# A change to a kernel

A Trainium2 kernel in raw Bass. Each change is traced through the code before it is run; then its result is given, and at the end why.

## The inputs

From the reference program:

~~~python
kernel_name = 'mk_hybrid_d2_jaxref_r8_632e92'
~~~

The reference program's inputs, by name, type and shape:

~~~text
L0_attn_a_X: float32 [2, 1024, 256]
L0_attn_a_Wq: float32 [256, 512]
L0_attn_a_Wk: float32 [256, 256]
L0_attn_a_Wv: float32 [256, 256]
L0_attn_a_Wo: float32 [512, 256]
L0_attn_b_Wq: float32 [256, 256]
L0_attn_b_Wk: float32 [256, 64]
L0_attn_b_Wv: float32 [256, 64]
L0_attn_b_Wproj: float32 [256, 256]
L0_ffn_W1: float32 [512, 256]
L0_ffn_b1: float32 [512]
L0_ffn_W2: float32 [512, 512]
L0_ffn_b2: float32 [512]
L0_ffn_W3: float32 [256, 512]
L0_ffn_b3: float32 [256]
L1_attn_a_Wq: float32 [256, 512]
L1_attn_a_Wk: float32 [256, 128]
L1_attn_a_Wv: float32 [256, 64]
L1_attn_a_Wo: float32 [256, 256]
L1_attn_a_lq1: float32 [16, 16]
L1_attn_a_lq2: float32 [16, 16]
L1_attn_a_lk1: float32 [16, 16]
L1_attn_a_lk2: float32 [16, 16]
L1_attn_a_rms_w: float32 [16]
L1_attn_b_Wq: float32 [256, 256]
L1_attn_b_Wk: float32 [256, 256]
L1_attn_b_Wv: float32 [256, 256]
L1_attn_b_Wo: float32 [256, 256]
L1_attn_b_Wbeta: float32 [256, 16]
L1_attn_b_ln_w: float32 [16, 16]
L1_attn_b_ln_b: float32 [16, 16]
L1_attn_b_Wg1: float32 [256, 16]
L1_attn_b_Wg2: float32 [16, 256]
L1_attn_b_norm_w: float32 [256]
L1_ffn_gate_W_packed: int32 [2048, 128]
L1_ffn_gate_scales: float32 [2048, 8]
L1_ffn_up_W_packed: int32 [2048, 128]
L1_ffn_up_scales: float32 [2048, 8]
L1_ffn_down_W_packed: int32 [256, 1024]
L1_ffn_down_scales: float32 [256, 64]
~~~

## The kernel

This version passes the check below. Parts that the changes do not touch are left out, as marked.

~~~python
from contextlib import ExitStack
import concourse.bass as bass
import numpy as np
from concourse import mybir
F32 = mybir.dt.float32
BF16 = mybir.dt.bfloat16
F8 = mybir.dt.float8e4
F32R = mybir.dt.float32r
I32 = mybir.dt.int32
ALU = mybir.AluOpType
ACT = mybir.ActivationFunctionType
AX = mybir.AxisListType
ds = bass.ds
P = 128
B, T, C = 2, 1024, 256
TOK = B * T
TILES = TOK // P
BT = T // P
KC = C // P
QB = 512
NEG = -1.0e30
class Phase:
    def __init__(self, nc, tag):
        self.nc, self.tag, self.sems, self.stack = nc, tag, [], ExitStack()
# ... lines 25 to 37 left out
def load_and_constants(nc, m, x_d):
    ph = Phase(nc, "init")
    filled, made = ph.sem("filled"), ph.sem("made")
    with nc.Block() as block:
        @block.sync
        def _(sp):
            for q in range(4):
                b, t = q // 2, q % 2 * 4
                sp.dma_start(m.x[:, 4 * q:4 * q + 4, :],
                             x_d[b, t * P:(t + 4) * P, :].rearrange("(t p) c -> p t c", p=P)).then_inc(m.x_in[q], 16)
        @block.gpsimd
        def _(pool):
# ... lines 50 to 53 left out
            pool.memset(m.keep[:], 1.0).then_inc(filled, 1)
# ... lines 55 to 61 left out
            pool.affine_select(out=m.keep[:], in_=m.keep[:], compare_op=ALU.is_ge, fill=0.0, base=0,
                               pattern=[[1, P]], channel_multiplier=-1).then_inc(made, 1)
        @block.vector
        def _(dve):
            dve.wait_ge(made, 1)
# ... lines 67 to 73 stand in the diff
        self.rstd = ph.sb("n_rstd", [P, TILES])
        self.shift = ph.sb("n_shift", [P, TILES])
        self.eps = ph.sb("n_eps", [P, 1])
        self.xn = ph.sb("n_xn", [P, 2, 4, C])
        self.eps_set, self.stats, self.variance, self.root = ph.sem("n_eps_set"), ph.sem("n_stats"), ph.sem("n_variance"), ph.sem("n_root")
        self.inverse, self.shifted = ph.sem("n_inverse"), ph.sem("n_shifted")
        self.scaled_d, self.scaled_a, self.turned = ph.sem("n_scaled_d"), ph.sem("n_scaled_a"), ph.sem("n_turned")
        self.rounded, self.ready_d, self.ready_a = ph.sem("n_rounded"), ph.sem("n_ready_d"), ph.sem("n_ready_a")
# ... lines 82 to 88 stand in the diff
        dve.memset(self.eps[:], 1e-5).then_inc(self.eps_set, 1)
    def dve_statistics(self, dve, q):
        if self.x_in is not None:
            dve.wait_ge(self.x_in[q], 16)
        for t in range(4 * q, 4 * q + 4):
            dve.bn_stats(self.st[:, t, :], self.m.x[:, t, :]).then_inc(self.stats, 1)
        for t in range(4 * q, 4 * q + 4):
            dve.wait_ge(self.stats, t + 1)
            dve.bn_aggr(self.mv[:, t, :], self.st[:, t, :]).then_inc(self.variance, 1)
    def dve_scale(self, dve, q):
        rstd, mv, of = self.rstd, self.mv, self.quarter(q)
        dve.wait_ge(self.root, q + 1)
        dve.reciprocal(rstd[:, of], rstd[:, of]).then_inc(self.inverse, 1)
        dve.wait_ge(self.inverse, q + 1)
        dve.scalar_tensor_tensor(self.shift[:, of], mv[:, of, 0], -1.0, rstd[:, of], ALU.mult, ALU.mult).then_inc(self.shifted, 1)
        if q >= 2:
            dve.wait_ge(self.turned, 2 * (q - 1))
        for k in (0, 1):
            t = 4 * q + k
            dve.tensor_scalar(self.xn[:, q % 2, k, :], self.m.x[:, t, :], mv[:, t, 0:1], rstd[:, t:t + 1],
                              ALU.subtract, ALU.mult).then_inc(self.scaled_d, 1)
    def act_root(self, act, q):
        if q == 0:
            act.wait_ge(self.eps_set, 1)
        act.wait_ge(self.variance, 4 * q + 4)
        act.activation(self.rstd[:, self.quarter(q)], self.mv[:, self.quarter(q), 1], ACT.Sqrt, bias=self.eps[:]).then_inc(self.root, 1)
    def act_scale(self, act, q):
        act.wait_ge(self.shifted, q + 1)
        if q >= 2:
            act.wait_ge(self.turned, 2 * (q - 1))
        for k in (2, 3):
            t = 4 * q + k
            act.activation(self.xn[:, q % 2, k, :], self.m.x[:, t, :], ACT.Identity, bias=self.shift[:, t:t + 1],
                           scale=self.rstd[:, t:t + 1]).then_inc(self.scaled_a, 1)
    def pe_turn(self, pe, q):
        if q >= 2:
            pe.wait_ge(self.ready_d, (2 if self.high is not None else 1) * (q - 1))
            if self.high is None:
                pe.wait_ge(self.ready_a, q - 1)
        for c in range(KC):
            for t in range(4):
                if c == 0 and t == 0:
                    pe.wait_ge(self.scaled_d, 2 * q + 2)
                if c == 0 and t == 2:
                    pe.wait_ge(self.scaled_a, 2 * q + 2)
                xn = self.xn[:, q % 2, t, :]
                last = pe.transpose(self.m.ps[:, self.bank(q, c), t * P:(t + 1) * P],
                                    xn[:, c::2] if self.interleave else xn[:, c * P:(c + 1) * P], self.m.ident[:])
            last.then_inc(self.turned, 1)
    def act_high(self, act, q):
        for c in range(KC):
            act.wait_ge(self.turned, 2 * q + c + 1)
            act.copy(self.high[:, c, self.cols(q)], self.m.ps[:, self.bank(q, c), :]).then_inc(self.rounded, 1)
    def dve_low(self, dve, q):
        for c in range(KC):
            dve.wait_ge(self.rounded, 2 * q + c + 1)
            dve.tensor_tensor(self.low[:, c, self.cols(q)], self.m.ps[:, self.bank(q, c), :],
                              self.high[:, c, self.cols(q)], ALU.subtract).then_inc(self.ready_d, 1)
    def act_keep(self, act, q):
        act.wait_ge(self.turned, 2 * q + 1)
        act.copy(self.keep[:, 0, self.cols(q)], self.m.ps[:, self.bank(q, 0), :]).then_inc(self.ready_a, 1)
    def dve_keep(self, dve, q):
        dve.wait_ge(self.turned, 2 * q + 2)
        dve.tensor_copy(self.keep[:, 1, self.cols(q)], self.m.ps[:, self.bank(q, 1), :]).then_inc(self.ready_d, 1)
def project_rope(nc, m, tag, w_d, tiles, wv_d, kv, hd, vpad, cos_d, sin_d, scr, v_sb, first, two=False, x_loads=None, x_in=None):
    ph = Phase(nc, tag)
    PB = 4
    w = ph.sb("w", [P, KC, 2 * tiles * P])
    wv = ph.sb("wv", [P, KC, kv * hd])
    cos = ph.sb("cos", [P, T])
    sin = ph.sb("sin", [P, T])
    loaded, table_in, wv_in = ph.sem("loaded"), ph.sem("table_in"), ph.sem("wv_in")
    def loads(sp):
# ... lines 162 to 164 left out
        sp.dma_start(wv[:], wv_d.rearrange("(k p) n -> p k n", p=P)).then_inc(wv_in, 16)
    if x_loads is not None:
        ph.take_over(x_loads)
    norm = Norm(nc, m, ph, keep=m.xnT, x_in=x_in)
# ... lines 169 to 171 left out
    rest = ph.sb("rest", [P, 2, QB])
    parts = ph.sb("parts", [P, PB, 2, QB], F32R) if two else ph.sb("parts", [P, PB, 3, QB], BF16)
    product, turned, summed = ph.sem("product"), ph.sem("turned"), ph.sem("summed")
    high, low1, mid, low2 = ph.sem("high"), ph.sem("low1"), ph.sem("mid"), ph.sem("low2")
# ... lines 176 to 181 stand in the diff
        @block.sync
        def _(sp):
            loads(sp)
            for n, (mt, tb) in enumerate(items):
# ... lines 186 to 191 left out
                if n >= half:
                    for k in range((n - half) * share, min((n - half + 1) * share, first.count)):
                        first.load(sp, k)
# ... lines 195 to 197 left out
        def _(pe):
            norm.pe_turn(pe, 0)
            norm.pe_turn(pe, 1)
            pe.wait_ge(loaded, 16)
            for n, (mt, tb) in enumerate(items):
                if mt == 0:
                    if 1 <= tb and tb + 1 < TOK // QB:
                        norm.pe_turn(pe, tb + 1)
                    pe.wait_ge(norm.ready_d, tb + 1)
                    pe.wait_ge(norm.ready_a, tb + 1)
                if n >= 2:
                    pe.wait_ge(turned, 2 * (n - 1))
                for s in range(2):
                    for k in range(KC):
                        col = (s * tiles + mt) * P
# ... lines 213 to 226 stand in the diff
                mt, tb = items[n]
                at, a = (tb * QB) % T, n % 2
                dve.wait_ge(product, n + 1)
                dve.tensor_tensor(tc[:, a, :], m.ps[:, 2 * a, :], cos[:, at:at + QB], ALU.mult).then_inc(turned, 1)
                dve.tensor_tensor(ts[:, a, :], m.ps[:, 2 * a + 1, :], sin[:, at:at + QB], ALU.mult).then_inc(turned, 1)
            def add(n):
                a = n % 2
                dve.wait_ge(turned, 2 * n + 2)
                if n >= 2:
                    dve.wait_ge(high, n - 1)
                    if two:
                        dve.wait_ge(low2, n - 1)
                dve.tensor_tensor(r[:, a, :], tc[:, a, :], ts[:, a, :], ALU.add).then_inc(summed, 1)
            def remainder(n):
                a = n % 2
                dve.wait_ge(high, n + 1)
# ... lines 243 to 246 left out
            if vpad > hd:
                dve.memset(v_sb[:], 1.0).then_inc(padded, 1)
            norm.dve_set(dve)
            norm.dve_statistics(dve, 0)
            norm.dve_statistics(dve, 1)
            norm.dve_scale(dve, 0)
            norm.dve_scale(dve, 1)
            norm.dve_keep(dve, 0)
            norm.dve_statistics(dve, 2)
            norm.dve_keep(dve, 1)
            norm.dve_scale(dve, 2)
            norm.dve_statistics(dve, 3)
            norm.dve_scale(dve, 3)
            dve.wait_ge(table_in, 32)
            for n in range(len(items)):
                if n in (tiles, 2 * tiles):
                    norm.dve_keep(dve, n // tiles + 1)
# ... lines 264 to 266 left out
                add(n)
# ... lines 268 to 270 left out
        def _(pool):
            for n in range(len(items)):
                a = n % 2
                if two:
                    pool.wait_ge(high, n + 1)
# ... lines 276 to 282 left out
        def _(act):
            def first_part(n):
                a = n % 2
                act.wait_ge(summed, n + 1)
# ... lines 287 to 292 stand in the diff
            norm.act_root(act, 0)
            norm.act_root(act, 1)
            norm.act_scale(act, 0)
            norm.act_scale(act, 1)
            norm.act_keep(act, 0)
            norm.act_root(act, 2)
            norm.act_keep(act, 1)
            norm.act_scale(act, 2)
            norm.act_root(act, 3)
            norm.act_scale(act, 3)
            for n in range(len(items)):
                if n in (tiles, 2 * tiles):
                    norm.act_keep(act, n // tiles + 1)
# ... lines 306 to 319 stand in the diff
Q_TWO, K_TWO = (0, 0, 1), (0, 1, 0)
HG = 4
GB = 16 // HG
# ... lines 323 to 345 left out
class FirstGroup:
    def __init__(self, nc, tag, scr, wo_d, hd, kv_in_group, q_rows, plain):
        ph = self.ph = Phase(nc, tag)
        self.q_parts, self.k_parts = (Q_PARTS, K_PARTS) if plain else (Q_TWO, K_TWO)
        self.kind = BF16 if plain else F32R
        self.per = len(self.q_parts)
        rows, aug = self.per * hd, 3 if plain else 0
        self.raw = (lambda tile: tile) if plain else (lambda tile: tile.bitcast(F32))
        self.wo = ph.sb("wo", [P, GB, C])
        self.q_st = ph.sb("q_st", [rows + aug, 2, HG, T], self.kind)
        self.k_st = ph.sb("k_st", [rows + aug, 2, kv_in_group, T], self.kind)
        self.wo_loaded, self.staged = ph.sem("wo_loaded"), [ph.sem("staged0"), ph.sem("staged1")]
        if plain:
            self.q_row = ph.sb("q_row", [rows, 2, HG, T], BF16)
            self.k_row = ph.sb("k_row", [rows, 2, T], BF16)
            self.row_staged = [ph.sem("row_staged0"), ph.sem("row_staged1")]
        self.count = self.per + (7 if plain else 1)
        self.scr, self.wo_d, self.hd, self.kv_in_group, self.q_rows, self.plain = scr, wo_d, hd, kv_in_group, q_rows, plain
    def heads(self, part, first, count, g):
        b = g // GB
        return self.scr[part, first * self.hd:(first + count) * self.hd, b * T:(b + 1) * T].rearrange("(h d) t -> d h t", d=self.hd)
    def stage_part(self, sp, g, n):
        j, par, row = g % GB, g % 2, slice(n * self.hd, (n + 1) * self.hd)
# ... lines 369 to 373 left out
    def stage_row_part(self, sp, g, n):
        b, j, par, row = g // GB, g % GB, g % 2, slice(n * self.hd, (n + 1) * self.hd)
        sp.dma_start(self.q_row[row, par, :, :], self.heads(Q_PARTS[n], j * HG, HG, g)).then_inc(self.row_staged[par], 16)
        k0 = self.q_rows + j * self.hd
        sp.dma_start(self.k_row[row, par, :],
                     self.scr[K_PARTS[n], k0:k0 + self.hd, b * T:(b + 1) * T]).then_inc(self.row_staged[par], 16)
# ... lines 380 to 387 left out
def attention(nc, m, tag, v_sb, first, scale, softcap, ffn_weights=None):
    ph = Phase(nc, tag)
    ph.take_over(first.ph)
    plain, hd, kv_in_group, per = first.plain, first.hd, first.kv_in_group, first.per
# ... lines 392 to 422 left out
    steps = [(qb, kt) for qb in range(T // QB) for kt in range((qb + 1) * QB // P)]
# ... lines 424 to 441 left out
    with nc.Block() as block:
        @block.sync
        def _(sp):
# ... lines 445 to 449 left out
            for g in range(B * GB):
# ... lines 451 to 456 left out
                if ffn_weights is not None:
                    if g >= 2:
                        sp.wait_ge(w_split, g - 1)
                    w_d, row, width = ffn_weights[g]
                    sp.dma_start(w_st[:, g % 2, :].rearrange("p (k n) -> p k n", n=width),
                                 w_d[row:row + P * 512 // width, :].rearrange("(k p) n -> p k n", p=P)).then_inc(w_in[g % 2], 16)
# ... lines 463 to 572 left out
        def _(act):
# ... lines 574 to 593 left out
            def copy_raw(i, u):
                g, par, s, qb, *_ = place(u)
                if s in ends:
                    wait(act, weighed, i, PER, u + 1)
                    wait(act, y_scaled, i, 2 * NQ, g * NQ + qb)
                    act.copy(y_raw[:], m.ps[:, 4, :]).then_inc(raw_copied, 1)
# ... lines 600 to 604 left out
        def _(pool):
# ... lines 606 to 622 left out
            else:
# ... lines 624 to 631 left out
                def split_weights(i, u):
# ... lines 633 to 635 left out
                    high, low = (t[:, ds(i * 2 + g, 1), :].rearrange("p a n -> p (a n)") for t in m.ffn_split)
                    pool.wait_ge(w_in[par], i * 16 + (g // 2 + 1) * 16)
                    pool.tensor_copy(high, w_st[:, par, :]).then_inc(w_rounded, 1)
                    wait(pool, w_rounded, i, 2, g + 1)
                    pool.tensor_tensor(low, w_st[:, par, :], high, ALU.subtract).then_inc(w_split, 1)
                pipelined(pool, [(1, mask), (0, split_weights)], PER, ITERS)
        @block.vector
        def _(dve):
# ... lines 644 to 674 left out
            def accrue(i, u):
# ... lines 676 to 683 left out
                else:
                    wait(dve, accrued, i, PER, u)
                    dve.tensor_tensor(total, total, tile, ALU.add).then_inc(accrued, 1)
# ... lines 687 to 719 left out
            def add(half):
                def run(i, u):
# ... lines 722 to 727 left out
                    dve.tensor_tensor(rows_x, rows_x, m.ps[:, 7 if plain else 6 + half, :]
                                      .rearrange("p (t c) -> p t c", c=C), ALU.add).then_inc(o_added, 1)
                return run
            if plain:
                pipelined(dve, [(0, maxima), (18, invert(0, 4)), (18, invert(1, 4)), (19, invert(2, 4)), (19, invert(3, 4)),
                                (19, normalise(4)), (20, add(0)), (21, add(1)), (0, join_maxima), (2, split_maxima)],
                          PER, ITERS, lead=24)
            else:
                pipelined(dve, [(3, accrue), (3, read_y), (4, read_z), (4, invert(0, 4)), (5, invert(1, 4)), (6, invert(2, 4)),
                                (6, invert(3, 4)), (6, normalise(4)), (7, add(0)), (8, add(1))], PER, ITERS, lead=12)
# ... lines 738 to 746 left out
def relu_ffn(nc, m, tag, w1_d, b1_d, w2_d, b2_d, w3_d, b3_d, fp4, chunks):
    ph = Phase(nc, tag)
    H = 512
    HT = H // P
    WCOLS = (KC + HT) * H + HT * C
    w_high, w_low = (t[:].rearrange("p a n -> p (a n)") for t in m.ffn_split)
    W1, W2, W3 = 0, KC * H, (KC + HT) * H
    x_high = ph.sb("x_high", [P, KC, TOK], F32R)
    x_low = ph.sb("x_low", [P, KC, TOK], F32R)
    b1 = ph.sb("b1", [P, HT])
    b2 = ph.sb("b2", [P, HT])
    b3 = ph.sb("b3", [P, C])
    loaded = ph.sem("loaded")
    def loads(sp):
        sp.dma_start(b1[:], b1_d).then_inc(loaded, 16)
        sp.dma_start(b2[:], b2_d).then_inc(loaded, 16)
        sp.dma_start(b3[:], b3_d.partition_broadcast(P)).then_inc(loaded, 16)
        cols = slice(chunks[0] * C, (chunks[-1] + 1) * C)
# ... lines 765 to 769 left out
    bits = ph.sb("bits", [P, 2, 3, C], I32)
    code = ph.sb("code", [P, 3, C], I32)
    weight = ph.sb("weight", [P, 2, 3, C])
# ... lines 773 to 779 stand in the diff
        raw = packed[:, :, c * C:(c + 1) * C]
        if step == 0:
            dve.wait_ge(p_loaded, 32)
# ... lines 783 to 785 left out
        elif k == 1:
            dve.tensor_scalar(bits[:, 1], raw, 0 if odd else 4, 0x80, ALU.logical_shift_left,
                              ALU.bitwise_and).then_inc(cracked, 1)
        elif k == 2:
# ... lines 790 to 798 left out
    def keep_high(act, p):
# ... lines 800 to 802 left out
        act.copy(split[:, p % 2, 0], weight[:, p % 2]).then_inc(part_high, 1)
# ... lines 804 to 807 left out
    h1_high = ph.sb("h1_high", [P, HT, QB], F32R)
    h1_low = ph.sb("h1_low", [P, HT, QB], F32R)
    h2_high = ph.sb("h2_high", [P, HT, QB], F32R)
    h2_low = ph.sb("h2_low", [P, HT, QB], F32R)
    b3_added = ph.sem("b3_added")
    p1, p2, p3 = ph.sem("p1"), ph.sem("p2"), ph.sem("p3")
    high1, high2, whole, lowered, added = (ph.sem("high1"), ph.sem("high2"), ph.sem("whole"),
                                       ph.sem("lowered"), ph.sem("added"))
    NB = TOK // QB
    with nc.Block() as block:
# ... lines 818 to 829 stand in the diff
            loads(sp)
            for p, (c, odd) in enumerate(parts):
                sp.wait_ge(part_low, p + 1)
                sp.dma_start(fp4["split"][chunks[c]][:, :, :, odd, :].rearrange("p s w n -> p (s w) n"),
# ... lines 834 to 837 left out
        def _(pe):
            def three(out, left, right, lhs, rhs, k, K):
                (l_high, l_low), (r_high, r_low) = left, right
                pe.matmul(out, lhs(l_high), rhs(r_high), start=(k == 0), stop=False)
                pe.matmul(out, lhs(l_high), rhs(r_low), start=False, stop=False)
                return pe.matmul(out, lhs(l_low), rhs(r_high), start=False, stop=(k == K - 1))
            def first(i):
                if i > 0:
# ... lines 846 to 853 stand in the diff
                                     lambda t: t[:, k, i * QB:(i + 1) * QB], k, KC)
                    last.then_inc(p1, 1)
# ... lines 856 to 862 stand in the diff
                        last = three(m.ps[:, 4 + o, :], (w_high, w_low), (h1_high, h1_low),
                                     lambda t: t[:, W2 + k * H + o * P:W2 + k * H + (o + 1) * P],
                                     lambda t: t[:, k, :], k, HT)
# ... lines 866 to 898 stand in the diff
                act.wait_ge(product, HT * i + o + 1)
                act.activation(high[:, o, :], m.ps[:, j, :], ACT.Relu, bias=bias[:, o:o + 1]).then_inc(highed, 1)
                if n >= 2:
                    act.wait_ge(lowered, n - 1)
                act.activation(h[:, n % 2, :], m.ps[:, j, :], ACT.Relu, bias=bias[:, o:o + 1]).then_inc(whole, 1)
                if n >= 8 and n % 4 == 0:
                    keep_high(act, n // 4 - 2)
            for i in range(NB):
                if i > 0:
# ... lines 908 to 919 stand in the diff
        def _(dve):
            def remainder(i, j, high, low, highed):
                o, n = j % HT, 2 * HT * i + j
                dve.wait_ge(whole, n + 1)
                dve.wait_ge(highed, HT * i + o + 1)
                dve.tensor_tensor(low[:, o, :], h[:, n % 2, :], high[:, o, :], ALU.subtract).then_inc(lowered, 1)
                if n >= 2:
                    crack(dve, n - 2)
            def add(i):
# ... lines 929 to 959 stand in the diff
def gated_ffn(nc, m, a, tag):
    ph = Phase(nc, tag)
    NT, NB = MLP // P, TOK // QB
    steps = [(i, n) for i in range(NB) for n in range(NT)]
    w_in = [ph.sem(f"w_in{c}") for c in range(MLP // C)]
    w = ph.sb("w", [P, MLP // C, 2, 3, 2, C], F32R)
    x_high = ph.sb("x_high", [P, KC, TOK], F32R)
    x_low = ph.sb("x_low", [P, KC, TOK], F32R)
# ... lines 968 to 974 stand in the diff
    it_low = ph.sb("it_low", [P, 2, QB], F32R)
    gate, up, gelued, gated = ph.sem("gate"), ph.sem("up"), ph.sem("gelued"), ph.sem("gated")
    high, low, down, added = ph.sem("high"), ph.sem("low"), ph.sem("down"), ph.sem("added")
    with nc.Block() as block:
# ... lines 979 to 982 left out
        def _(pe):
            def first(s):
                i, n = steps[s]
                if n == 0:
                    pe.wait_ge(norm.ready_d, KC * (i + 1))
                if i == 0 and n % 2 == 0:
                    pe.wait_ge(w_in[n // 2], 16)
                cols, tok = slice((n % 2) * P, (n % 2 + 1) * P), slice(i * QB, (i + 1) * QB)
                for part, bank, done, free in ((0, 0, gate, gelued), (1, 2, up, gated)):
                    if s >= 2:
                        pe.wait_ge(free, s - 1)
                    for k in range(KC):
                        out, w_high, w_low = m.ps[:, bank + s % 2, :], w[:, n // 2, 0, part, k, cols], w[:, n // 2, 1, part, k, cols]
                        pe.matmul(out, w_high, x_high[:, k, tok], start=(k == 0), stop=False)
                        pe.matmul(out, w_high, x_low[:, k, tok], start=False, stop=False)
                        last = pe.matmul(out, w_low, x_high[:, k, tok], start=False, stop=(k == KC - 1))
                    last.then_inc(done, 1)
            def second(s):
                i, n = steps[s]
                pe.wait_ge(low, s + 1)
                if n == 0 and i > 0:
# ... lines 1004 to 1040 stand in the diff
                act.activation(ge[:, s % 2, :], m.ps[:, s % 2, :], ACT.Gelu_apprx_tanh).then_inc(gelued, 1)
                act.wait_ge(gated, s + 1)
                if s >= 2:
                    act.wait_ge(down, s - 1)
                act.copy(it_high[:, s % 2, :], it[:, s % 2, :]).then_inc(high, 1)
        @block.vector
        def _(dve):
# ... lines 1048 to 1068 stand in the diff
                    dve.wait_ge(high, s - 1)
                dve.tensor_tensor(it[:, s % 2, :], ge[:, s % 2, :], m.ps[:, 2 + s % 2, :], ALU.mult).then_inc(gated, 1)
                if n == 0 and i > 0:
                    finish(i - 1)
                dve.wait_ge(gated, s + 1)
                dve.wait_ge(high, s + 1)
                if s >= 2:
                    dve.wait_ge(down, s - 1)
                dve.tensor_tensor(it_low[:, s % 2, :], it[:, s % 2, :], it_high[:, s % 2, :], ALU.subtract).then_inc(low, 1)
            finish(NB - 1)
    ph.close()
class FirstPair:
    def __init__(self, nc, tag, a, scr):
        ph = self.ph = Phase(nc, tag)
        self.hd = 16
        self.q_st = ph.sb("q_st", [96, 2, 2 * HG, T], BF16)
        self.k_st = ph.sb("k_st", [96, 2, 2, T], BF16)
        self.lv = ph.sb("lv", [P, 4, 256])
        self.staged, self.lam_loaded = [ph.sem("staged0"), ph.sem("staged1")], ph.sem("lam_loaded")
        self.a, self.scr, self.count = a, scr, 10
    def stage_part(self, sp, g, n):
        j, b, row = g // 2, g % 2, slice(n * self.hd, (n + 1) * self.hd)
        tok = slice(b * T, (b + 1) * T)
        sp.dma_start(self.q_st[row, b, :, :], self.scr[Q_PARTS[n], j * 128:(j + 1) * 128, tok]
                     .rearrange("(h d) t -> d h t", d=self.hd)).then_inc(self.staged[b], 16)
        sp.dma_start(self.k_st[row, b, :, :], self.scr[K_PARTS[n], 512 + j * 32:512 + (j + 1) * 32, tok]
                     .rearrange("(h d) t -> d h t", d=self.hd)).then_inc(self.staged[b], 16)
# ... lines 1096 to 1102 left out
def diff_attention(nc, m, a, tag, v_sb, first):
    ph = Phase(nc, tag)
    ph.take_over(first.ph)
    HD, U = first.hd, HG * BT
# ... lines 1107 to 1109 left out
    q_st, k_st, lv, staged, lam_loaded = first.q_st, first.k_st, first.lv, first.staged, first.lam_loaded
# ... lines 1111 to 1140 left out
    with nc.Block() as block:
        @block.sync
        def _(sp):
            for g in range(2 * GB):
# ... lines 1145 to 1150 left out
                sp.dma_start(v_st[:, b, :, :], v_sb[:, b * BT:(b + 1) * BT, j, :]).then_inc(v_staged[b], 16)
# ... lines 1152 to 1213 left out
        def _(act):
# ... lines 1215 to 1232 left out
            def copy_out(i, u):
                if u % HG == HG - 1:
                    wait(act, valued, i, QUADS, u // HG + 1)
                    wait(act, returned, i, QUADS, u // HG)
                    act.copy(outT[:], m.ps[:, 6, 0:P]).then_inc(out_copied, 1)
            def keep_result(i, u):
                b, h, t, L = place(u)
                if h == HG - 1:
                    wait(act, returned, i, QUADS, u // HG + 1)
                    dst = m.y_tok[:, b * BT + t, ds((i + u // PER) * HG, HG), :]
                    act.copy(dst, m.ps[:, 7, 0:P].rearrange("p (h d) -> p h d", h=HG)[:, :, 0:HD + 1]).then_inc(result_kept, 1)
# ... lines 1244 to 1272 left out
        def _(dve):
# ... lines 1274 to 1278 left out
            dve.tensor_reduce(dots[:], lv[:, 0:4:2, :].rearrange("p n (h d) -> p n h d", d=HD), AX.X,
                              ALU.add).then_inc(lam_step, 1)
# ... lines 1281 to 1308 left out
            def mix(i, u):
# ... lines 1310 to 1317 left out
                dve.tensor_tensor_reduce(t2[:, u % 4, 0:L], e[:, k, 0, 0:L], e[:, k, 1, 0:L], rz[:, k, 0:1], -3.0e38,
                                         ALU.add, ALU.max, top[:, k:k + 1]).then_inc(lowered, 1)
            pipelined(dve, [(0, maxima(0)), (3, mix), (1, coefficients), (0, maxima(1))], PER, ITERS, lead=16)
    ph.close()
def norm_project(nc, m, tag, w_d, g_d, eps, factor):
    ph = Phase(nc, tag)
# ... lines 1324 to 1331 left out
    turned, copied, product, added = ph.sem("turned"), ph.sem("copied"), ph.sem("product"), ph.sem("added")
# ... lines 1333 to 1343 left out
    with nc.Block() as block:
# ... lines 1345 to 1349 left out
        def _(dve):
# ... lines 1351 to 1355 left out
            def mean_square(q):
# ... lines 1357 to 1359 left out
                dve.scalar_tensor_tensor(of(ms, q), of(zz, q), 16.0 * eps, of(ms, q), ALU.mult, ALU.add).then_inc(summed, 1)
# ... lines 1361 to 1368 left out
            def add(q):
                dve.wait_ge(product, q + 1)
                b = 4 + 2 * (q % 2)
                dve.tensor_tensor(of(m.x, q), of(m.x, q), m.ps[:, b:b + 2, :].rearrange("p a (t c) -> p (a t) c", c=C),
                                  ALU.add).then_inc(added, 1)
            slots([(1, mean_square), (2, scale), (4, add)])
        @block.scalar
        def _(act):
# ... lines 1377 to 1381 left out
            def copy(q):
                act.wait_ge(turned, q + 1)
                if q >= 2:
                    act.wait_ge(product, q - 1)
                b = 2 * (q % 2)
                act.copy(yT[:, q % 2], m.ps[:, b:b + 2, :]).then_inc(copied, 1)
            slots([(0, square), (1, square_root), (2, copy)])
        @block.tensor
        def _(pe):
# ... lines 1391 to 1399 left out
            def project(q):
                pe.wait_ge(copied, q + 1)
                if q >= 2:
                    pe.wait_ge(added, q - 1)
# ... lines 1404 to 1424 left out
def scan_and_ffn(nc, m, a, tag, out_d):
    ph = Phase(nc, tag)
    OCT, RING = 8, 16
    PAIR = 2 * CH
    NBLK, TB = NCH // OCT, B * P
    NT = MLP // P
# ... lines 1431 to 1435 left out
    S = ph.sb("S", [P, NG, CH])
# ... lines 1437 to 1463 left out
    x_high = ph.sb("x_high", [P, 2, KC, TB], F32R)
    x_low = ph.sb("x_low", [P, 2, KC, TB], F32R)
    ge = ph.sb("ge", [P, 2, TB])
    it = ph.sb("it", [P, 2, TB])
    it_high = ph.sb("it_high", [P, 4, TB], F32R)
    it_low = ph.sb("it_low", [P, 4, TB], F32R)
# ... lines 1470 to 1502 left out
    high, low, down, finished = ph.sem("high"), ph.sem("low"), ph.sem("down"), ph.sem("finished")
# ... lines 1504 to 1523 left out
    KH, QH, AT, DOWN, MISC = 0, 1, 2, 6, 7
# ... lines 1525 to 1539 left out
    def keep(e, j):
# ... lines 1541 to 1567 left out
    with nc.Block() as block:
# ... lines 1569 to 1642 left out
        def _(pool):
# ... lines 1644 to 1650 left out
            def remainder(odd):
                def run(n):
# ... lines 1653 to 1655 left out
                    pool.tensor_tensor(it_low[:, r % 4, :], it[:, r % 2, :], it_high[:, r % 4, :],
                                       ALU.subtract).then_inc(low, 1)
                return run
            def gain_and_base(j):
# ... lines 1660 to 1663 left out
                pool.tensor_tensor(y[:, j % 2], y[:, j % 2], base_gain[:, j % 2, 0], ALU.add).then_inc(o_gained, 1)
# ... lines 1665 to 1677 left out
            def p_outputs(j):
                row = lambda n: p_lw[:, n:n + 1, :].to_broadcast([P, B, C])
                reach(pool, p_q_in, j + 1)
                was_kept(pool, j - 1)
                pool.tensor_tensor(p_og[:, 0], p_q[:], row(1), ALU.add).then_inc(p_out, 1)
# ... lines 1683 to 1685 left out
                pool.tensor_tensor(p_og[:, 1], p_gate[:], row(0), ALU.mult).then_inc(p_out, 1)
# ... lines 1687 to 1691 left out
        def _(pe):
# ... lines 1693 to 1731 left out
            def hidden(r, part, done):
# ... lines 1733 to 1746 left out
                for k in range(KC):
                    out = m.ps[:, bank_of(r, part), 0:TB]
                    w_high, w_low = weights(q // 2)[:, 0, part, k, cols], weights(q // 2)[:, 1, part, k, cols]
# ... lines 1750 to 1758 left out
            def project_down(odd):
                def run(n):
# ... lines 1761 to 1765 left out
                    w_high, w_low = weights(q // 2)[:, 0, 2, q % 2, :], weights(q // 2)[:, 1, 2, q % 2, :]
                    for t in range(B):
                        out, tok = m.ps[:, DOWN, t * C:(t + 1) * C], slice(t * P, (t + 1) * P)
# ... lines 1769 to 1810 left out
            def p_small_products(j):
# ... lines 1812 to 1814 left out
                for c in range(KC):
                    pe.matmul(m.ps[0:16, 3, 0:TB], p_wg1[:, c, :], p_xnT[:, c, :], start=(c == 0), stop=(c == KC - 1),
                              skip_group_check=True)
# ... lines 1818 to 1826 left out
            def p_gates(j):
                reach(pe, p_g1_in, j + 1)
                reach(pe, p_v_in, j + 1)
                for b in range(B):
                    last = pe.matmul(m.ps[:, 6, b * C:(b + 1) * C], p_g1T[:, b * P:(b + 1) * P], p_wg2[:], start=(b == 0), stop=True,
                                     skip_group_check=True)
# ... lines 1833 to 1858 left out
        def _(act):
            def copy(n):
                reach(act, qh_ready, n + 1)
                act.copy(tb[:, n, :, 0:CH], m.ps[:, QH, 0:NG * CH].rearrange("p (g e) -> p g e", g=NG)).then_inc(qh_copied, 1)
# ... lines 1863 to 2156 left out
        m.keep = sb("keep", [P, P])
        m.warm = sb("warm", [P, QB], BF16)
        m.later_q = sb("later_q", [P, P], BF16)
        m.ps = ctx.enter_context(nc.psum_tensor("ps", [P, 8, 512], F32))
        m.x_loads = Phase(nc, "x")
        m.x_in = [m.x_loads.sem(f"in{q}") for q in range(4)]
# ... lines 2163 to 2166 left out
def STAGES(nc, m, a, out_d):
    kept = ExitStack()
    def attn_softcap():
        m.ffn_split = [kept.enter_context(nc.sbuf_tensor(name, [P, 8, 512], F32R)) for name in ("ffn_high", "ffn_low")]
        with nc.sbuf_tensor("v_a", [P, TILES, 8, 32], F32) as v_sb:
            first = FirstGroup(nc, "fa", a["scr_a"], a["wo_a"], 32, 2, 512, plain=False)
            with nc.sbuf_tensor("xnT_a", [P, KC, TOK], F32) as m.xnT:
                project_rope(nc, m, "pa", a["wqk_a"], 6, a["wv_a"], 8, 32, 32, a["cos_a"], a["sin_a"], a["scr_a"], v_sb,
                             first, two=True, x_loads=m.x_loads, x_in=m.x_in)
# ... lines 2176 to 2180 left out
    def attn_plain():
        with nc.sbuf_tensor("v_b", [P, TILES, 4, 32], F32) as v_sb:
            first = FirstGroup(nc, "fb", a["scr_b"], a["wo_b"], 16, 1, 256, plain=True)
            with nc.sbuf_tensor("xnT_b", [P, KC, TOK], F32) as m.xnT:
# ... lines 2185 to 2188 left out
    def attn_diff():
        with nc.sbuf_tensor("y_tok", [P, TILES, 16, 17], F32) as m.y_tok:
            with nc.sbuf_tensor("v_d", [P, TILES, 4, 32], F32) as v_sb:
                first = FirstPair(nc, "fd", a, a["scr_d"])
                with nc.sbuf_tensor("xnT_d", [P, KC, TOK], F32) as m.xnT:
# ... lines 2194 to 2203 left out
def rope_tables(hd, interleaved, factor=1.0):
# ... lines 2205 to 2273 left out
~~~

## The check

Each version is built for the chip and then run in the instruction-level simulator with its race detector on. The run must end, and the outputs must be finite and agree with the reference within bounds. A version can fail by a data race, a semaphore race, a deadlock, NaN or inf, wrong values, a read of memory that it has not written, or a refusal by the build. The simulator fills memory that was never written with NaN and refuses most reads of bytes that still belong to an earlier tile. The race detector takes semaphore waits and drains, with what follows from them, as order. Queue order serves between TensorE's matmuls and transposes, except in the row-tile case below; on another engine it does not order a compute instruction's write after an earlier compute instruction's read, whatever the distance. It also counts as data races, when nothing orders them, two engines on one PSUM bank and 32-partition quadrant, reads included; two matmuls from different row tiles of one tiling mode into one bank and quadrant; and two Pool instructions in which different Q7 cores both read or both write the same 16 partitions, the cores being counted from each operand's start partition. A wait on an engine's compute instruction covers its earlier compute instructions. Most reads of SBUF or PSUM bytes last written under another tensor's name are refused, padding included.

## Change 1, to the kernel above

~~~diff
--- before.py
+++ after.py
@@ -67,7 +67,9 @@
             dve.tensor_copy(m.ident_b[:], m.ident[:]).then_inc(made, 1)
     ph.close()
 class Norm:
-    def __init__(self, nc, m, ph, keep=None, high=None, low=None, interleave=False, x_in=None):
+    def __init__(self, nc, m, ph, keep=None, high=None, low=None, interleave=False, x_in=None,
+                 banks=(4, 6, 4, 6)):
+        self.banks = banks
         self.m, self.keep, self.high, self.low, self.interleave, self.x_in = m, keep, high, low, interleave, x_in
         self.st = ph.sb("n_st", [P, TILES, 6])
         self.mv = ph.sb("n_mv", [P, TILES, 2])
@@ -82,7 +84,7 @@
     def quarter(self, q):
         return slice(4 * q, 4 * q + 4)
     def bank(self, q, c):
-        return 4 + 2 * (q % 2) + c
+        return self.banks[q] + c
     def cols(self, q):
         return slice(q * QB, (q + 1) * QB)
     def dve_set(self, dve):
@@ -176,6 +178,8 @@
     stored = [ph.sem(f"stored{p}") for p in range(PB)]
     v_product, v_copied, padded = ph.sem("v_product"), ph.sem("v_copied"), ph.sem("padded")
     items = [(mt, tb) for tb in range(TOK // QB) for mt in range(tiles)]
+    v_first, v_items = tiles + 1, 3 * tiles - 1
+    v_of = lambda n: range(max(n - v_first, 0) * TILES // v_items, max(n + 1 - v_first, 0) * TILES // v_items)
     half = len(items) // 2
     share = -(-first.count // half)
     with nc.Block() as block:
@@ -213,14 +217,17 @@
                         last = pe.matmul(m.ps[:, 2 * (n % 2) + s, :], w[:, k, col:col + P],
                                          m.xnT[:, k, tb * QB:(tb + 1) * QB], start=(k == 0), stop=(k == KC - 1))
                 last.then_inc(product, 1)
-            pe.wait_ge(wv_in, 16)
-            for t in range(TILES):
-                if t >= 4:
-                    pe.wait_ge(v_copied, t - 3)
-                for k in range(KC):
-                    last = pe.matmul(m.ps[:, 4 + t % 4, 0:kv * hd], m.xnT[:, k, t * P:(t + 1) * P], wv[:, k, :],
-                                     start=(k == 0), stop=(k == KC - 1))
-                last.then_inc(v_product, 1)
+                for t in v_of(n):
+                    if t == 0:
+                        pe.wait_ge(wv_in, 16)
+                        pe.wait_ge(norm.ready_d, 3)
+                        pe.wait_ge(norm.ready_a, 3)
+                    if t >= 2:
+                        pe.wait_ge(v_copied, t - 1)
+                    for k in range(KC):
+                        last = pe.matmul(m.ps[:, 4 + t % 2, 0:kv * hd], m.xnT[:, k, t * P:(t + 1) * P], wv[:, k, :],
+                                         start=(k == 0), stop=(k == KC - 1))
+                    last.then_inc(v_product, 1)
         @block.vector
         def _(dve):
             def rotate(n):
@@ -287,6 +294,12 @@
                 if n >= PB:
                     act.wait_ge(stored[n % PB], 16 * (n // PB))
                 act.copy(parts[:, n % PB, 0, :], r[:, a, :]).then_inc(high, 1)
+            def keep_values(t):
+                if t == 0 and vpad > hd:
+                    act.wait_ge(padded, 1)
+                act.wait_ge(v_product, t + 1)
+                act.copy(v_sb[:, t, :, 0:hd],
+                         m.ps[:, 4 + t % 2, 0:kv * hd].rearrange("p (h d) -> p h d", h=kv)).then_inc(v_copied, 1)
             def second_part(n):
                 act.wait_ge(low1, n + 1)
                 act.copy(parts[:, n % PB, 1, :], rest[:, n % 2, :]).then_inc(mid, 1)
@@ -306,14 +319,10 @@
                 first_part(n)
                 if n >= 1 and not two:
                     second_part(n - 1)
+                for t in v_of(n):
+                    keep_values(t)
             if not two:
                 second_part(len(items) - 1)
-            if vpad > hd:
-                act.wait_ge(padded, 1)
-            for t in range(TILES):
-                act.wait_ge(v_product, t + 1)
-                act.copy(v_sb[:, t, :, 0:hd],
-                         m.ps[:, 4 + t % 4, 0:kv * hd].rearrange("p (h d) -> p h d", h=kv)).then_inc(v_copied, 1)
     ph.close()
 Q_PARTS = (0, 0, 0, 1, 1, 2)
 K_PARTS = (0, 1, 2, 0, 1, 0)
@@ -773,7 +782,7 @@
     split = ph.sb("split", [P, 2, 2, 3, C], F32R)
     p_loaded, cracked = ph.sem("p_loaded"), ph.sem("cracked")
     part_high, part_low, part_stored = ph.sem("part_high"), ph.sem("part_low"), [ph.sem("part_stored0"), ph.sem("part_stored1")]
-    norm = Norm(nc, m, ph, high=x_high, low=x_low)
+    norm = Norm(nc, m, ph, high=x_high, low=x_low, banks=(4, 6, 6, 6))
     def crack(dve, step):
         p, k = step // 4, step % 4
         c, odd = parts[p]
@@ -818,12 +827,16 @@
         @block.gpsimd
         def _(pool):
             pool.wait_ge(loaded, 48)
-            for t in range(TILES):
-                if t % 4 == 0:
-                    pool.wait_ge(norm.scaled_d, t // 2 + 2)
-                    pool.wait_ge(norm.scaled_a, t // 2 + 2)
-                pool.tensor_tensor(m.x[:, t, :], m.x[:, t, :], b3[:], ALU.add).then_inc(b3_added, 1)
+            def add_bias(q):
+                pool.wait_ge(norm.scaled_d, 2 * q + 2)
+                pool.wait_ge(norm.scaled_a, 2 * q + 2)
+                for t in range(4 * q, 4 * q + 4):
+                    pool.tensor_tensor(m.x[:, t, :], m.x[:, t, :], b3[:], ALU.add).then_inc(b3_added, 1)
+            add_bias(0)
+            add_bias(1)
             for p in range(len(parts)):
+                if p in (1, 3):
+                    add_bias((p + 3) // 2)
                 keep_low(pool, p)
         @block.sync
         def _(sp):
@@ -846,8 +859,6 @@
                     pe.wait_ge(whole, 2 * HT * (i - 1) + HT)
                 pe.wait_ge(norm.ready_d, KC * (i + 1))
                 for o in range(HT):
-                    if i == 0 and o >= 2:
-                        norm.pe_turn(pe, o)
                     for k in range(KC):
                         last = three(m.ps[:, o, :], (w_high, w_low), (x_high, x_low),
                                      lambda t: t[:, W1 + k * H + o * P:W1 + k * H + (o + 1) * P],
@@ -856,7 +867,12 @@
             def second(i):
                 for o in range(HT):
                     if i > 0:
-                        pe.wait_ge(added, HT * (i - 1) + o + 1)
+                        if o < 2:
+                            pe.wait_ge(added, HT * (i - 1) + 2 * o + 2)
+                        elif o == 2:
+                            pe.wait_ge(norm.ready_d, KC * min(i + 2, NB))
+                    elif o == 2:
+                        pe.wait_ge(norm.ready_d, KC * 2)
                     for k in range(HT):
                         if o == 0:
                             pe.wait_ge(lowered, 2 * HT * i + k + 1)
@@ -866,33 +882,31 @@
                     last.then_inc(p2, 1)
             def third(i):
                 pe.wait_ge(lowered, 2 * HT * i + 2 * HT)
+                pe.wait_ge(whole, 2 * HT * i + 2 * HT)
                 for t in range(HT):
                     for k in range(HT):
-                        last = three(m.ps[:, 4 + t, 0:C], (h2_high, h2_low), (w_high, w_low),
+                        last = three(m.ps[:, 4 + t // 2, (t % 2) * C:(t % 2 + 1) * C], (h2_high, h2_low), (w_high, w_low),
                                      lambda u: u[:, k, t * P:(t + 1) * P],
                                      lambda u: u[:, W3 + k * C:W3 + (k + 1) * C], k, HT)
                     last.then_inc(p3, 1)
             norm.pe_turn(pe, 0)
+            first(0)
             norm.pe_turn(pe, 1)
-            first(0)
-            pe.wait_ge(norm.ready_d, 4 * KC)
             for i in range(NB):
                 second(i)
                 if i + 1 < NB:
                     first(i + 1)
+                if i + 2 < NB:
+                    pe.wait_ge(whole, 2 * HT * i + 2 * HT)
+                    norm.pe_turn(pe, i + 2)
                 third(i)
         @block.scalar
         def _(act):
             norm.act_root(act, 0)
+            norm.act_scale(act, 0)
+            norm.act_high(act, 0)
             norm.act_root(act, 1)
-            norm.act_scale(act, 0)
             norm.act_scale(act, 1)
-            norm.act_high(act, 0)
-            norm.act_root(act, 2)
-            norm.act_high(act, 1)
-            norm.act_scale(act, 2)
-            norm.act_root(act, 3)
-            norm.act_scale(act, 3)
             act.wait_ge(loaded, 48)
             def relu(i, j, product, bias, high, highed):
                 o, n = j % HT, 2 * HT * i + j
@@ -908,12 +922,15 @@
                     act.wait_ge(p2, HT * i)
                 for j in range(HT):
                     relu(i, j, p1, b1, h1_high, high1)
-                    if i == 0 and j in (1, 2):
-                        norm.act_high(act, j + 1)
+                if i + 1 < NB:
+                    norm.act_high(act, i + 1)
                 if i > 0:
                     act.wait_ge(p3, HT * i)
                 for j in range(HT, 2 * HT):
                     relu(i, j, p2, b2, h2_high, high2)
+                if i + 2 < NB:
+                    norm.act_root(act, i + 2)
+                    norm.act_scale(act, i + 2)
             for p in (len(parts) - 2, len(parts) - 1):
                 keep_high(act, p)
         @block.vector
@@ -929,31 +946,30 @@
                 for t in range(HT):
                     dve.wait_ge(p3, HT * i + t + 1)
                     row = m.x[:, HT * i + t:HT * i + t + 1, :]
-                    dve.tensor_tensor(row, row, m.ps[:, 4 + t:5 + t, 0:C], ALU.add).then_inc(added, 1)
+                    dve.tensor_tensor(row, row, m.ps[:, 4 + t // 2:5 + t // 2, (t % 2) * C:(t % 2 + 1) * C],
+                                      ALU.add).then_inc(added, 1)
             norm.dve_set(dve)
             norm.dve_statistics(dve, 0)
+            norm.dve_scale(dve, 0)
             norm.dve_statistics(dve, 1)
-            norm.dve_scale(dve, 0)
+            norm.dve_low(dve, 0)
             norm.dve_scale(dve, 1)
-            norm.dve_low(dve, 0)
-            norm.dve_statistics(dve, 2)
-            norm.dve_low(dve, 1)
-            norm.dve_scale(dve, 2)
-            norm.dve_statistics(dve, 3)
-            norm.dve_scale(dve, 3)
             for i in range(NB):
                 for j in range(HT):
                     remainder(i, j, h1_high, h1_low, high1)
-                    if i == 0 and j in (1, 2):
-                        norm.dve_low(dve, j + 1)
-                if i == 1:
-                    dve.wait_ge(b3_added, TILES)
+                if i + 1 < NB:
+                    norm.dve_low(dve, i + 1)
                 if i > 0:
+                    dve.wait_ge(b3_added, HT * i)
                     add(i - 1)
                 for j in range(HT, 2 * HT):
                     remainder(i, j, h2_high, h2_low, high2)
+                if i + 2 < NB:
+                    norm.dve_statistics(dve, i + 2)
+                    norm.dve_scale(dve, i + 2)
             for step in (30, 31):
                 crack(dve, step)
+            dve.wait_ge(b3_added, HT * NB)
             add(NB - 1)
     ph.close()
 MLP = 2048
@@ -968,7 +984,8 @@
     def loads(sp):
         for c in range(MLP // C):
             sp.dma_start(w[:, c].bitcast(F32), a["split"][c]).then_inc(w_in[c], 16)
-    norm = Norm(nc, m, ph, interleave=True, high=x_high, low=x_low)
+    norm = Norm(nc, m, ph, interleave=True, high=x_high, low=x_low, banks=(6, 6, 6, 6))
+    TURN_AT = 5
     ge = ph.sb("ge", [P, 2, QB])
     it = ph.sb("it", [P, 2, QB])
     it_high = ph.sb("it_high", [P, 2, QB], F32R)
@@ -1004,37 +1021,32 @@
                     pe.wait_ge(added, i)
                 w_high, w_low = w[:, n // 2, 0, 2, n % 2, :], w[:, n // 2, 1, 2, n % 2, :]
                 for t in range(4):
-                    out, tok = m.ps[:, 4 + t, 0:C], slice(t * P, (t + 1) * P)
-                    pe.matmul(out, it_high[:, s % 2, tok], w_high, start=(n == 0), stop=False)
-                    pe.matmul(out, it_high[:, s % 2, tok], w_low, start=False, stop=False)
-                    last = pe.matmul(out, it_low[:, s % 2, tok], w_high, start=False, stop=(n == NT - 1))
+                    out, tok = m.ps[:, 4 + t // 2, (t % 2) * C:(t % 2 + 1) * C], slice(t * P, (t + 1) * P)
+                    pe.matmul(out, it_high[:, s % 2, tok], w_high, start=(n == 0 and t % 2 == 0), stop=False, skip_group_check=True)
+                    pe.matmul(out, it_high[:, s % 2, tok], w_low, start=False, stop=False, skip_group_check=True)
+                    last = pe.matmul(out, it_low[:, s % 2, tok], w_high, start=False, stop=(n == NT - 1), skip_group_check=True)
                 last.then_inc(down, 1)
             norm.pe_turn(pe, 0)
-            norm.pe_turn(pe, 1)
             first(0)
-            norm.pe_turn(pe, 2)
-            for s in range(len(steps)):
+            for s, (i, n) in enumerate(steps):
                 if s + 1 < len(steps):
                     first(s + 1)
-                if s == 0:
-                    norm.pe_turn(pe, 3)
-                    pe.wait_ge(norm.ready_d, 4 * KC)
                 second(s)
+                if n == TURN_AT and i + 1 < NB:
+                    norm.pe_turn(pe, i + 1)
         @block.scalar
         def _(act):
             norm.act_root(act, 0)
+            norm.act_scale(act, 0)
             norm.act_root(act, 1)
-            norm.act_scale(act, 0)
-            norm.act_scale(act, 1)
             norm.act_high(act, 0)
             norm.act_root(act, 2)
-            norm.act_high(act, 1)
-            norm.act_scale(act, 2)
             norm.act_root(act, 3)
-            norm.act_scale(act, 3)
-            norm.act_high(act, 2)
-            norm.act_high(act, 3)
-            for s in range(len(steps)):
+            for s, (i, n) in enumerate(steps):
+                if n == TURN_AT - 2 and i + 1 < NB:
+                    norm.act_scale(act, i + 1)
+                if n == TURN_AT + 2 and i + 1 < NB:
+                    norm.act_high(act, i + 1)
                 act.wait_ge(gate, s + 1)
                 if s >= 2:
                     act.wait_ge(gated, s - 1)
@@ -1048,21 +1060,20 @@
             def finish(i):
                 dve.wait_ge(down, NT * (i + 1))
                 x_block = m.x[:, 4 * i:4 * i + 4, :]
-                dve.tensor_tensor(x_block, x_block, m.ps[:, 4:8, 0:C], ALU.add).then_inc(added, 1)
+                dve.tensor_tensor(x_block, x_block, m.ps[:, 4:6, :].rearrange("p a (t c) -> p (a t) c", c=C),
+                                  ALU.add).then_inc(added, 1)
             norm.dve_set(dve)
             norm.dve_statistics(dve, 0)
             norm.dve_statistics(dve, 1)
             norm.dve_scale(dve, 0)
-            norm.dve_scale(dve, 1)
+            norm.dve_statistics(dve, 2)
             norm.dve_low(dve, 0)
-            norm.dve_statistics(dve, 2)
-            norm.dve_low(dve, 1)
-            norm.dve_scale(dve, 2)
             norm.dve_statistics(dve, 3)
-            norm.dve_scale(dve, 3)
-            norm.dve_low(dve, 2)
-            norm.dve_low(dve, 3)
             for s, (i, n) in enumerate(steps):
+                if n == TURN_AT - 2 and i + 1 < NB:
+                    norm.dve_scale(dve, i + 1)
+                if n == TURN_AT + 2 and i + 1 < NB:
+                    norm.dve_low(dve, i + 1)
                 dve.wait_ge(gelued, s + 1)
                 dve.wait_ge(up, s + 1)
                 if s >= 2:
~~~

### Trace

1. The diff, hunk by hunk.
   - `Norm` gains `banks`, default (4,6,4,6), and `bank(q, c)` becomes `self.banks[q] + c`.
   - `project_rope`: `v_of` spreads 16 value tiles over the items on banks 4 and 5. Act copies them in the item loop through `keep_values`.
   - `relu_ffn`: banks (4,6,6,6). Pool splits the bias into `add_bias`. PE moves its turns, changes the waits in `second`, and packs two token tiles per bank in `third`. Act and DVE are reordered, and `add` reads packed columns.
   - `gated_ffn`: banks (6,6,6,6), output packed into banks 4 and 5, norm turns at `n == 5`, `finish` reads banks 4:6.

2. Default banks. For q = 0..3 the old formula gives 4, 6, 4, 6, and so does the tuple. Users of `Norm` without the argument see no change.

3. `v_of` with tiles = 6: 24 items, `v_first` 7, `v_items` 17.
   - n=7 gives range(0,0), n=8 gives t=0, n=23 gives t=15.
   - t=12 falls at n=20, inside tb=3 (n from 18), where PE has already waited for `ready_d` and `ready_a` 4. t=8 needs quarter 2, and the wait for 3 at t=0 covers it.
   - With 5 tiles, t=0 falls at n=6 and t=12 at n=17, after n=15. With 3 tiles, t=0 and 1 fall at n=4, and t=12 and 13 at n=10, after n=9.
   - The values are all present before they are read.

4. Can value products land on turn banks in use? Quarter 2 turned into banks 4 and 5. Act reads 4 (`ready_a` 3) and DVE reads 5 (`ready_d` 3), and both are waited at t=0. Quarter 3 goes to 6 and 7. Between value tiles `pe.wait_ge(v_copied, t - 1)` frees the bank of t-2. At t=2 it asks for 1, which is tile 0. Closed by those waits.

5. Can that interleaving deadlock? PE at t=0 needs keep(2), which DVE and Act issue at n = tiles, before the item of t=0. Act's copy at item n waits for `v_product`, which PE issues right after product n, needing only earlier copies. No cycle. `v_sb` padding is ordered by `padded` before the first copy.

6. `relu_ffn`, turns. Quarter 0 uses 4 and 5, quarter 1 uses 6 and 7.
   - `second(0)` writes bank 4+o. At o=0 `lowered` follows the h1 work, while `ready_d` 2 in `first(0)` frees 4 and 5. At o=2 it waits for `ready_d` 4, which frees 6 and 7.
   - Turn 2 uses banks 6 and 7 after `whole` 8, when Act has finished both Relu reads of those banks. Quarter 1's reads ended before `ready_d` 4.
   - For i=1, o=2, the wait is `ready_d` 6, covering quarter 2. For i=2 and i=3 it is 8.

7. `relu_ffn`, progress. PE turn 2 needs `scaled_d` and `scaled_a` 6. DVE and Act scale quarter 2 after their second halves of i=0, which need only `second(0)`. Act's high(2) comes after h1 of i=1, and PE has issued `first(1)` and the turn before. DVE `add(0)` needs `b3_added` 4, which Pool reaches from scaling 0 alone. No cycle shows in the printed lines. The bodies of `crack` and `keep_low` are partly left out.

8. Bias order. `add_bias(2)` and `add_bias(3)` wait for both scale counts, 6 and 8, so the statistics and scale reads of `m.x` come first. `add(i-1)` waits for `b3_added` at `HT * i`, which is 4 for rows 0..3. Closed.

9. `third` now writes `m.ps[:, 4 + t // 2, (t % 2) * C:(t % 2 + 1) * C]`. Slots: t=0 bank 4 columns 0:256, t=1 bank 4 columns 256:512, t=2 and 3 bank 5. Does the `start=True` of t=1 spoil t=0? The PSUM page of the Trainium skill says such a start clears bits and leaves data alone. All twelve matmuls of t=0 precede t=1, so the value stays. The arithmetic survives.

10. Who reads bank 4 meanwhile? `last.then_inc(p3, 1)` fires once per t.
    - DVE `add(i)` does `dve.wait_ge(p3, HT * i + t + 1)` and reads `m.ps[:, 4 + t // 2:5 + t // 2, ...]`.
    - For i=0, t=0 the wait is met at `p3` = 1. At that point PE goes straight on to t=1, writing the other half of bank 4, with nothing waiting for DVE. Before the change each t had its own bank.
    - The pair is a DVE read of bank 4 columns 0:256 and a PE write of columns 256:512, on all four quadrants. The PSUM page of the Trainium skill counts disjoint columns of one bank and quadrant as a collision.

11. Does something earlier on DVE hold `add(0)` until `p3` = 4? Before it come the h1 remainders of i=1 (waiting for `whole` and `high1`), `dve_low(2)` (for `rounded`), and `b3_added` 4. Act waits for `p3` 4 only after its h1 Relus and `act_high(2)`, so the increments DVE consumed precede that wait. The turn behind `rounded` stands before `third(0)` on PE. None of these follows the t=1 products.

12. The last call removes reliance on hidden waits in the middle. `third(3)` is PE's last work in the printed loop. Before `add(3)` DVE has the remainders of i=3, which feed `third(3)`, then cracks 30 and 31 and `b3_added` 16. The printed Act tail after its last Relu holds only `keep_high` for the last two parts. At t=0 only `p3` 13 orders the read, while the t=1 matmuls, ending at 14, remain unordered. The same happens for t=2 against t=3 in bank 5.

13. `second` for i>0 waits for `added` 4(i-1)+2 at o=0 and 4(i-1)+4 at o=1. That protects later overwrites and does nothing for PE's own t=1 write against the t=0 read.

14. `gated_ffn`. Start is set only for n=0 with t even, so odd t finds clear bits and overwrites, then accumulates. `finish(i)` waits for `down` 16(i+1), after all writes to the block, and `added` holds the next block. Turn 1 follows `second(5)`. Act and DVE scale at n=3 and read the turn at n=7, before `first(16)` needs `ready_d` 4. Turn 2 then finds 6 and 7 free. No fault.

15. Weighing. The projection and gated changes close on their waits. The packed output of `relu_ffn` leaves DVE reading half a PSUM bank while TensorE writes the other half, ordered by nothing on any schedule. No certain hang or build refusal was found to come ahead of it. The forecast is a data race by PSUM bank conflict.

Verdict before the run: it fails with a data race (chance of passing: 4 in 100).

### Result

The version failed with a data race.

~~~text
PsumBankConflict: PSUM bank conflict (core 0): DVE READ(ps) and the earlier PE WRITE(ps) both use PSUM bank 4, partitions 0-31, and nothing orders them: the earlier instruction is PE instruction #1200 and engine DVE is only synchronized with PE instructions through #1188.
Prior Instruction I-3186 :  PE Matmult out=[dt.float32@ps_set+2304:[[4096, 128], [1, 256]]] in=[dt.float32r@ffn_high_set+3840:[[4096, 128], [1, 256]], dt.float32r@f2_h2_low_set+1664:[[2048, 128], [1, 128]]] start_tensor_calc=False stop_tensor_calc=True tile_size=(128, 128) tile_position=(0, 0)  update:S[f2_p3]++1
Current Instruction I-3909 : DVE TensorTensor wait:S[f2_p3]>=1 out=[dt.float32@x_set:[[4096, 128], [1, 256]]] in=[dt.float32@x_set:[[4096, 128], [1, 256]], dt.float32@ps_set+2048:[[4096, 128], [1, 256]]] op=AluOpType.add  update:S[f2_added]++1
~~~

## Trying a fix

Step 10 found it: DVE I-3909 waits only for `f2_p3` 1, reached at PE #1188. I-3186, PE #1200, ends t=1 twelve matmuls later in bank 4's other half. The wait in `add` must count both tiles of a bank; bank 5 has the same slip.

~~~diff
--- before.py
+++ after.py
@@ -945,5 +945,5 @@
             def add(i):
                 for t in range(HT):
-                    dve.wait_ge(p3, HT * i + t + 1)
+                    dve.wait_ge(p3, HT * i + t // 2 * 2 + 2)
                     row = m.x[:, HT * i + t:HT * i + t + 1, :]
                     dve.tensor_tensor(row, row, m.ps[:, 4 + t // 2:5 + t // 2, (t % 2) * C:(t % 2 + 1) * C],
~~~

The waits become `p3` 4i+2, 4i+2, 4i+4 and 4i+4, so each bank is read only after its second tile. PE overwrites bank 4 after `added` 4(i-1)+2 and bank 5 after 4(i-1)+4, both already waited. `third(i)` waits for no `added` of its own block, so no cycle arises. What remains is a second fault behind this one, in the turns, in `gated_ffn` or in left-out lines; the printed waits there close. Chance of passing: 88 in 100.

The patched version passed the check.

The run confirms that raising the `p3` wait in `add` to the bank's second tile cures the fault, and the second fault that the forecast left open did not appear in the check; the patched version was not run on a chip. It gives up only the overlap of DVE's read with the odd tile's matmuls, and keeps the packing. A wait on `added` before each odd tile in `third` would be another place, holding PE instead; that was not run.

## Why change 1 failed

The rule is the check's: two engines on one PSUM bank and 32-partition quadrant, with nothing ordering them, conflict, reads included, and disjoint columns do not help. Until the change, the separate bank of each tile made a wait for that tile alone enough.

A run on a chip would go wrong if the accesses overlap in time. The PSUM page measures a TensorE write against a VectorE read of one bank and quadrant, disjoint columns included, as `PSUM_COLLISION`, with mostly wrong data read.

The trace in hindsight. The forecast was right. Steps 10 and 11 decided it: the wait that releases the read does not cover the odd tile, and no earlier DVE wait does. The result confirms both.

Step 7 is false in a detail: "Pool reaches from scaling 0 alone". Pool first executes `pool.wait_ge(loaded, 48)`, so the three bias loads are needed too. No cycle follows from it. Step 5 slips in the same way with "needing only earlier copies": at t=0 PE also waits for `wv_in`, whose load SP issues before its item loop, so no cycle follows there either.

Step 7 also rests on left-out lines of `crack` and `keep_low`. The patched version leaves `crack`, `keep_low`, the projection, `gated_ffn` and the `b3_added` code unchanged, so its pass settles those doubts for the check.

To carry over. When a change packs two matmul outputs into one PSUM bank, check that each read by another engine is ordered against every write to that bank and quadrant, not only the write of its own columns, whichever side waits, and recount the counts that those waits use.
